# A change to a kernel

A Trainium2 kernel in raw Bass. Each change is traced through the code before it is run; then its result is given, and at the end why.

## The inputs

The reference program's inputs, by name, type and shape:

~~~text
x: float32 [16, 256, 256]
ctx_1024: float32 [16, 256, 256]
g_xattn: float32 [1]
g_ffn: float32 [1]
L0_xattn_w_q: float32 [256, 256]
L0_xattn_b_q: float32 [256]
L0_xattn_w_k: float32 [256, 256]
L0_xattn_b_k: float32 [256]
L0_xattn_w_v: float32 [256, 256]
L0_xattn_b_v: float32 [256]
L0_xattn_w_o: float32 [256, 256]
L0_xattn_b_o: float32 [256]
L0_ffn_conf_w: float32 [8, 256]
L0_ffn_conf_b: float32 [8]
L0_ffn_gate_w: float32 [8, 1024, 256]
L0_ffn_up_w: float32 [8, 1024, 256]
L0_ffn_down_w: float32 [8, 256, 1024]
L0_ffn_wealth: float32 [8]
~~~

## The kernel

This version passes the check below. Parts that the changes do not touch are left out, as marked.

~~~python
import concourse.bass as bass
from concourse import mybir
from contextlib import ExitStack
BATCHES, SEQ, D = 16, 256, 256
HEADS, DK = 16, 16
EXPERTS, INNER = 8, 1024
P = 128
TOKENS = BATCHES * SEQ
HC = D // P
QT = SEQ // P
SLOT = 32
GROUPS = HEADS * SLOT // P
HPG = P // SLOT
STACK = 64
HPP = P // STACK
HPAIRS = HEADS // HPP
SHIFT = 3 * DK
TILE = 256
TT = TILE // P
FIRST = P
REGION = TOKENS + TILE
STAGES = 3
EARLY = 2
KNOWN = 13
ROW = 272
COMB = D
TOKCOL = D + EXPERTS
NFIRST, NCONST = 6, 13
BLOCKS = P // DK // HPP
MISC = 3
IC = INNER // P
PAIRS = IC // 2
WCOLS = 3 * HC * INNER
EPS = 1e-5
FAR = -3.0e38
fp32 = mybir.dt.float32
f32r = mybir.dt.float32r
i32 = mybir.dt.int32
ALU = mybir.AluOpType
ACT = mybir.ActivationFunctionType
AX = mybir.AxisListType
def build_program(nc, x, ctxT, wq, wk, wv, wo, bq, bk, bv, bo, confT, conf_b, wealth, g_attn, g_ffn,
                  gate_T, up_T, down_T, ident, tri, expert_row, expert_no, token_no, ones_at, pick_rows, pad_rows, out):
    disp = nc.dram_tensor("dispatched", [EXPERTS * REGION, ROW], fp32, kind="Internal").ap()
    with ExitStack() as keep:
        def sb(stack, name, shape, dt=fp32):
            return stack.enter_context(nc.sbuf_tensor(name, shape, dt))
        def sem(name):
            return keep.enter_context(nc.semaphore(name))
        stage = [sb(keep, f"stage{i}", [P, WCOLS]) for i in range(EARLY)]
        idn = sb(keep, "idn", [P, P])
        pads = sb(keep, "pads", [P, ROW])
        counts = sb(keep, "counts", [P, EXPERTS], i32)
# ... lines 54 to 59 stand in the diff
        s_padded = [sem("low_experts_padded"), sem("high_experts_padded")]
        third = WCOLS // 3
        def load_third(eng, e, n, to):
            of = (gate_T, up_T, down_T)[n][e % EXPERTS]
            eng.dma_start(to[:, n * third:(n + 1) * third], of).then_inc(s_stage[e % STAGES][n], 16)
# ... lines 65 to 72 stand in the diff
            experts[0](sp, *attention[0](sp))
        @block.tensor
        def _(pe):
            experts[1](pe, *attention[1](pe))
        @block.scalar
        def _(act):
            experts[2](act, *attention[2](act))
        @block.vector
        def _(dve):
# ... lines 82 to 88 stand in the diff
    def wait_ge(self, semaphore, value):
        if not isinstance(value, int):
            self.eng.reg_mov(self.register, value)
            value = self.register
        self.eng.wait_ge(*self.seen)
        self.eng.wait_ge(semaphore, value)
def attention_stage(nc, sb_in, sem, load_third, stage, disp, out, x, ctxT, wq, wk, wv, wo,
                    bq, bk, bv, bo, confT, conf_b, wealth, g_attn, g_ffn, ident, tri,
                    expert_row, expert_no, token_no, ones_at, pick_rows, pad_rows, idn, pads, s_padded, counts, tiles):
    with ExitStack() as own:
        def sb(name, shape, dt=fp32):
            return sb_in(own, name, shape, dt)
        cT = [sb(f"ctxT{i}", [P, HC, SEQ]) for i in range(2)]
        wq_s = sb("wq_s", [P, HC, D])
        wk_s = sb("wk_s", [P, HC, D])
        wv_s = sb("wv_s", [P, HC, D])
        xn = sb("xn", [P, QT, D])
        xT = sb("xT", [P, HC, SEQ])
        dense = {what: sb(f"{what}_dense", [P, HC, SEQ]) for what in "QK"}
        x_all = sb("x_all", [P, BATCHES, QT, D])
        high = {what: sb(f"{what}_high", [P, HC, SEQ], f32r) for what in "QK"}
        rest = {what: sb(f"{what}_rest", [P, HC, SEQ], f32r) for what in "QK"}
        picks = {what: sb(f"picks_{what}", [P, QT, P], f32r) for what in ("Q high", "Q rest", "K high", "K rest")}
        q = [sb(f"queries{i}", [P, HPAIRS, SEQ], f32r) for i in range(2)]
        k = [sb(f"keys{i}", [P, HPAIRS, SEQ], f32r) for i in range(2)]
        probs = [sb(f"probs{i}", [P, HPG, QT, SEQ]) for i in range(2)]
        wo_s = sb("wo_s", [P, HC, D])
        bq_s = sb("bq_s", [P, HC])
        bk_s = sb("bk_s", [P, HC])
        bv_s = sb("bv_s", [P, D])
        bo_s = sb("bo_s", [P, D])
        conf_s = sb("conf_s", [P, HC, EXPERTS])
        cb_s = sb("cb_s", [P, QT, EXPERTS])
        wealth_s = sb("wealth_s", [P, QT, EXPERTS])
        eoff = sb("eoff", [P, QT, EXPERTS])
        eno = sb("eno", [P, QT, EXPERTS])
        tok = sb("tok", [P, BATCHES * QT], i32)
        tri_s = sb("tri_s", [P, P])
        before = sb("before", [P, P], f32r)
# ... lines 128 to 172 left out
        scores = own.enter_context(nc.psum_tensor("scores", [P, HPP * QT, SEQ], fp32))
# ... lines 174 to 176 left out
        names = """x_loaded x_rest_loaded ctx_loaded consts_loaded pads_loaded pads_stored consts_made constants_ready
            misc_written ln_stats ln_chain ln_scaled ln_done ln2_chain ln2_stats ln2_scaled
            ln2_done bias_added q_split k_split high_chain unit_written unit_read first_loaded picks_loaded picks_ready half_made shifted max_scored max_taken pv_done pv_read
            sums_inverted first_rows_padded extra_known x2_stored sigmoid_half_ready route_chain masks_ready second_ready
            rows_chain rows_ready scattered count_chain counted values_made
            scale_chain scale2_chain""".split()
        s = {n: sem(n) for n in names}
        misc_read = [sem(f"misc_read{n}") for n in range(MISC)]
# ... lines 185 to 187 left out
        class Use:
# ... lines 189 to 198 left out
            def free(self, eng, what):
                n, uses = self.place(what)
                if not (isinstance(uses, int) and uses == 0):
# ... lines 202 to 209 left out
        def units_before(b):
            last = isinstance(b, int) and b == BATCHES - 1
            return b * len(UNITS) + (2 * len(STACKS) if not last else len(STACKS))
        def unit(b, what):
            order = [n for n in UNITS if n not in STACKS] if isinstance(b, int) and b >= BATCHES - 2 else UNITS
            return units_before(b) + order.index(what)
        def is_last(b):
            return isinstance(b, int) and b == BATCHES - 1
        def has_two_homes(b):
            return is_last(b)
# ... lines 220 to 238 left out
        ITER14 = Use(without(AHEAD), after_all(full_use(BATCHES - 3)))
# ... lines 240 to 242 left out
        def over_batches(eng, body):
            body(0, 0, ITER0, True, True, False, False)
            body(1, 1, ITER1, True, True, True, False)
            with eng.Fori(1, BATCHES // 2 - 1) as i:
                for b, par in ((i * 2, 0), (i * 2 + 1, 1)):
                    body(b, par, full_use(b), True, True, True, True)
            body(BATCHES - 2, 0, ITER14, False, True, True, True)
            body(BATCHES - 1, 1, ITER15, False, False, True, True)
        def of_batch(b, t):
            return x_all[:, bass.ds(b, 1), t, :].rearrange("p o d -> p (o d)")
        def is_first(b):
            return isinstance(b, int) and b == 0
# ... lines 255 to 263 left out
        def attention_over(eng):
            eng.wait_ge(s["counted"], 1)
            eng.wait_ge(s["second_ready"], BATCHES)
            eng.wait_ge(s["scattered"], BATCHES * 16 * 2 * QT)
            eng.wait_ge(s["x2_stored"], 16 * BATCHES)
        def pad_experts(eng, experts):
            eng.wait_ge(s["pads_loaded"], 16)
            eng.wait_ge(s["counted"], 1)
            for e in experts:
                n = eng.value_load(counts[0:1, e:e + 1], min_val=0, max_val=TOKENS)
                eng.dma_start(disp[bass.ds(n + e * REGION, TILE)].rearrange("(t p) d -> p t d", p=P),
                              pads[:].unsqueeze(1).to_broadcast([P, TT, ROW])).then_inc(s_padded[2 * e // EXPERTS], 16)
        def sync_attention(sp):
            def load_x(b, loaded="x_loaded"):
                sp.dma_start(x_all[:, b], x[b].rearrange("(t p) d -> p t d", p=P)).then_inc(s[loaded], 16)
            def load(of_all, name):
                for to, of in of_all:
                    sp.dma_start(to, of).then_inc(s[name], 16)
            def load_ctx(b, par):
                if not is_first(b):
                    sp.wait_ge(s["ctx_loaded"], b * 16)
                sp.dma_start(cT[par][:], ctxT[bass.ds(b, 1)].rearrange("o (c p) s -> p (o c) s", p=P)).then_inc(s["ctx_loaded"], 16)
            load_x(0)
            first = ((idn[:], ident), (wk_s[:], wk.rearrange("(c p) n -> p c n", p=P)), (bk_s[:], bk),
                     (wq_s[:], wq.rearrange("(c p) n -> p c n", p=P)), (bq_s[:], bq), (ones_row[:], ones_at))
            assert len(first) == NFIRST
            load(first[:1], "first_loaded")
            load_ctx(0, 0)
            load(first[1:], "first_loaded")
            load(((probs[0][:, :, 0, :], pick_rows),), "picks_loaded")
            load_ctx(1, 1)
            sp.wait_ge(s["x_loaded"], 16)
            load_x(1)
            consts = ((wv_s[:], wv.rearrange("(c p) n -> p c n", p=P)), (bv_s[:], bv),
                      (gates[:, 0:1], g_attn), (gates[:, 1:2], g_ffn), (bo_s[:], bo),
                      (wo_s[:], wo.rearrange("(c p) n -> p c n", p=P)),
                      (conf_s[:], confT.rearrange("(c p) n -> p c n", p=P)), (cb_s[:], conf_b),
                      (wealth_s[:], wealth), (eoff[:], expert_row), (eno[:], expert_no),
                      (tri_s[:], tri), (tok[:], token_no))
            assert len(consts) == NCONST
            load(consts, "consts_loaded")
            load(((pads[:], pad_rows),), "pads_loaded")
            def store_shift(b, par, use):
                use.read(sp, "MT")
                for u in range(HPP):
                    row_ = u * STACK + SHIFT
                    sp.dma_start(q[par][row_:row_ + 1].bitcast(fp32), max_rows[u * HPAIRS:(u + 1) * HPAIRS].bitcast(fp32)).then_inc(s["shifted"], 16)
            for b in range(2, BATCHES):
                load_x(b, "x_rest_loaded")
            store_shift(0, 0, PRO1)
            sp.wait_ge(s["pads_loaded"], 16)
            sp.dma_start(out[TOKENS:], pads[:, 0:D]).then_inc(s["pads_stored"], 16)
            for e in range(EARLY):
                sp.dma_start(disp[e * REGION:e * REGION + FIRST], pads[:]).then_inc(s["first_rows_padded"], 16)
            def store_residual(b, use):
                use.read(sp, "WO")
                sp.dma_start(out[bass.ds(b * SEQ, SEQ)].rearrange("(t p) d -> p t d", p=P),
                             x_all[:, bass.ds(b, 1)].rearrange("p o t d -> p (o t) d")).then_inc(s["x2_stored"], 16)
            def body(b, par, use, ahead, nxt, back, late):
# ... lines 323 to 328 stand in the diff
                    store_shift(b + 1, 1 - par, use)
            over_batches(sp, body)
            sp.wait_ge(s["scattered"], KNOWN * 16 * 2 * QT)
            return (lambda: store_residual(BATCHES - 1, EPILOGUE), lambda: pad_experts(sp, range(EXPERTS // 2)))
        def tensor_attention(pe):
            mm = nc.tensor.matmul
            def turn(source, what, use):
                use.free(pe, what)
                for t in range(QT):
                    for c in range(HC):
                        last = nc.tensor.transpose(use.bank(what)[:, c, t * P:(t + 1) * P], source[:, t, c * P:(c + 1) * P], idn[:])
                last.then_inc(s["misc_written"], 1)
            def turn_x(b, use):
                pe.wait_ge(s["ln_done"], b * QT + QT)
                turn(xn, "TX", use)
            def project(weights, source, what, use):
                use.free(pe, what)
                for o in range(HC):
                    for c in range(HC):
                        last = mm(use.bank(what)[:, o, :], weights[:, c, o * P:(o + 1) * P], source[:, c, :], start=c == 0, stop=c == HC - 1)
                last.then_inc(s["misc_written"], 1)
            def project_q(use):
                use.read(pe, "TX")
                project(wq_s, xT, "Q", use)
            def project_k(b, par, use):
                pe.wait_ge(s["ctx_loaded"], b * 16 + 16)
                project(wk_s, cT[par], "K", use)
            def project_v(par, use):
                use.free(pe, "V")
                for t in range(QT):
                    for c in range(HC):
                        last = mm(use.bank("V")[:, t, :], cT[par][:, c, t * P:(t + 1) * P], wv_s[:, c, :], start=c == 0, stop=c == HC - 1)
                last.then_inc(s["misc_written"], 1)
            def write_unit(n):
                if not (isinstance(n, int) and n == 0):
                    pe.wait_ge(s["unit_read"], n)
            def stack(b, what, c, n):
# ... lines 366 to 368 left out
                for i in range(QT):
                    for part, source in (("high", high), ("rest", rest)):
                        for half in range(HPP):
# ... lines 372 to 375 left out
            def max_scores(b, par, pair, units):
# ... lines 377 to 380 left out
                for t in range(QT):
                    for u in range(HPP):
# ... lines 383 to 385 left out
            def turn_maxima(b, use):
                pe.wait_ge(s["max_taken"], b * HPAIRS + HPAIRS)
                use.free(pe, "MT")
                for t in range(QT):
                    last = nc.tensor.transpose(use.bank("MT")[0:HEADS, 0, t * P:(t + 1) * P], max_neg[:, t, :], idn[:])
                last.then_inc(s["misc_written"], 1)
            def score(b, par, pair):
                if pair == 0:
                    pe.wait_ge(s["shifted"], b * (16 * HPP) + 16 * HPP)
                if has_two_homes(b) and pair > 0:
                    if pair == 1:
                        pe.wait_ge(s["max_taken"], BATCHES * HPAIRS)
# ... lines 398 to 401 left out
                for t in range(QT):
                    for u in range(HPP):
# ... lines 404 to 416 left out
            def turn_heads(b, t, use):
# ... lines 418 to 420 left out
                for g in range(GROUPS):
                    last = nc.tensor.transpose(use.bank(f"TO{t}")[:, g // 2, (g % 2) * P:(g % 2 + 1) * P], oS[:, g, t * P:(t + 1) * P], idn[:])
# ... lines 423 to 456 left out
            pe.wait_ge(s["first_loaded"], 16 * NFIRST)
# ... lines 458 to 478 left out
            def body(b, par, use, ahead, nxt, back, late):
# ... lines 480 to 488 left out
                if is_last(b):
# ... lines 490 to 512 left out
                if is_last(b):
# ... lines 514 to 537 left out
            last_batch = BATCHES - 1
# ... lines 539 to 544 left out
            def count_rows():
                pe.wait_ge(s["rows_ready"], BATCHES)
# ... lines 547 to 552 left out
        def scalar_attention(act):
            def exps(b, pair):
# ... lines 555 to 558 left out
                at = pair % 2 * HPP
                nc.scalar.activation(probs[g % 2][:, at:at + HPP].rearrange("p u t s -> p (u t) s"), home(b, pair),
# ... lines 561 to 571 left out
            def norm_x2(b, par):
                act.wait_ge(s["ln2_scaled"], b + 1)
                if not (isinstance(b, int) and b < 2):
# ... lines 575 to 606 left out
            act.wait_ge(s["first_loaded"], 16 * NFIRST)
# ... lines 608 to 658 left out
            def out_of_last():
                read_whole(oT[:], "TN", EPILOGUE)
                second_weight(BATCHES - 2)
            over_batches(act, body)
            return (out_of_last, lambda: norm_x2(BATCHES - 1, (BATCHES - 1) % 2), lambda: read_whole(x2T[:], "TX2", EPILOGUE),
                    lambda: sigmoid(EPILOGUE), lambda: second_weight(BATCHES - 1))
        def vector_attention(dve):
            V = nc.vector
            alone = Alone(dve, "dve_awaited", (s["x_loaded"], 16))
# ... lines 668 to 670 left out
            def stats_x(b):
                if isinstance(b, int) and b < 2:
                    dve.wait_ge(s["x_loaded"], b * 16 + 16)
                else:
                    dve.wait_ge(s["x_rest_loaded"], 16 * (BATCHES - 2))
                if not is_first(b):
                    alone.wait_ge(s["ln_stats"], b)
                link = chain(alone, "ln_chain", QT, b)
                for t in range(QT):
                    link(V.bn_stats(stats[:, t, :], of_batch(b, t)))
                if not is_first(b):
                    alone.wait_ge(s["ln_done"], b * QT)
# ... lines 683 to 692 left out
            def residual(b, use):
# ... lines 694 to 700 left out
                use.read(alone, "WO")
                link = chain(alone, "ln2_chain", QT, b)
# ... lines 703 to 713 left out
            def maxima(b, pair):
                dve.wait_ge(s["max_scored"], b * HPAIRS + (pair + 1))
                to = max_neg[:].rearrange("p t (u n) -> p u t n", u=HPP)[:, :, :, pair]
                V.tensor_reduce(to, maxps[:], AX.X, ALU.max, negate=True).then_inc(s["max_taken"], 1)
            def read_maxima(b, use):
                use.written(dve, "MT")
                if not is_first(b):
                    dve.wait_ge(s["shifted"], b * (16 * HPP))
# ... lines 722 to 810 left out
            def body(b, par, use, ahead, nxt, back, late):
# ... lines 812 to 814 left out
                if is_last(b):
# ... lines 816 to 826 left out
                max_of_next(2)
                if late:
                    first_choice(b - 2)
                max_of_next(3)
                if late:
                    second_choice(b - 2)
                if back:
                    residual(b - 1, use)
                max_of_next(4)
                if late:
                    positions(b - 2, par, use)
                max_of_next(5)
                max_of_next(6)
                max_of_next(7)
                if nxt:
                    read_maxima(b + 1, use)
                if back:
                    read_logits(b - 1, use)
            b = BATCHES - 1
            def out_of_last():
                norm_heads(b, 0, EPILOGUE)
                norm_heads(b, 1, EPILOGUE)
                first_choice(b - 1)
                second_choice(b - 1)
                residual(b, EPILOGUE)
                positions(b - 1, 1 - b % 2, EPILOGUE)
            def route_last():
                read_logits(b, EPILOGUE)
                first_choice(b)
                second_choice(b)
                positions(b, b % 2, EPILOGUE2)
            def count():
                EPILOGUE2.written(dve, "COUNT")
                link = chain(dve, "count_chain", 2, 0)
                link(V.tensor_copy(counts[:], EPILOGUE2.bank("COUNT")[:, 0, 0:EXPERTS]))
                link(V.tensor_scalar(tiles[:], EPILOGUE2.bank("COUNT")[:, 0, 0:EXPERTS], float(TILE - 1 - FIRST), None, ALU.add))
# ... lines 863 to 869 stand in the diff
                alone.wait_ge(s[stats_ready], b + 1)
                link = chain(alone, name, 3, b)
                link(G.tensor_scalar(rstd_[:], mv_[:, :, 1], EPS, None, ALU.add))
                link(G.tensor_tensor(rstd_[:], rstd_[:], minus_half[:], ALU.pow))
                link(G.tensor_tensor(shift_[:], mv_[:, :, 0], rstd_[:], ALU.mult))
                G.tensor_scalar(shift_[:], shift_[:], -1.0, None, ALU.mult).then_inc(s[done], 1)
            def scale_x(b):
                scale_of(b, "scale_chain", "ln_stats", mv, rstd, shift, "ln_scaled")
            def add_bias(b):
                pool.wait_ge(s["ln_done"], b * QT + QT)
                xb = x_all[:, bass.ds(b, 1)].rearrange("p o t d -> p (o t) d")
                G.tensor_tensor(xb, xb, bo_s[:].unsqueeze(1).to_broadcast([P, QT, D]), ALU.add).then_inc(s["bias_added"], 1)
            def split(b, what, use, units):
                use.read(alone, what)
                if not is_first(b):
                    alone.wait_ge(s["unit_written"], units)
                G.tensor_copy(high[what][:], dense[what][:]).then_inc(s["high_chain"], 1)
                alone.wait_ge(s["high_chain"], b * 2 + (1 if what == "K" else 2))
                G.tensor_tensor(rest[what][:], dense[what][:], high[what][:].bitcast(fp32),
                                ALU.subtract).then_inc(s["q_split" if what == "Q" else "k_split"], 1)
            def scatter(b, par):
                alone.wait_ge(s["rows_ready"], b + 1)
                for t in range(QT):
                    for c in range(2):
                        pool.indirect_dma_start(disp, bass.IndirectOffsetOnAxis(posi[:, c, t:t + 1], axis=0),
                                                row[par][:, t, :], None).then_inc(s["scattered"], 16)
            G.memset(minus_half[:], -0.5).then_inc(s["half_made"], 1)
# ... lines 897 to 906 stand in the diff
            pool.wait_ge(s["values_made"], 1)
            add_bias(0)
# ... lines 909 to 927 stand in the diff
                scatter(BATCHES - 1, (BATCHES - 1) % 2)
                pad_experts(pool, range(EXPERTS // 2, EXPERTS))
            over_batches(pool, body)
            scale_of(BATCHES - 1, "scale2_chain", "ln2_stats", mv2, rstd2, shift2, "ln2_scaled")
            return scatter_next_to_last, scatter_last
# ... lines 933 to 939 stand in the diff
        xg = sb("xg", [P, TT, ROW])
        x_early = sb("x_early", [P, HC, EARLY * FIRST])
        silu = [sb(f"silu{i}", [P, 2, TILE]) for i in range(2)]
# ... lines 943 to 962 stand in the diff
        down = [own.enter_context(nc.psum_tensor(f"down{i}", [P, 512], fp32)) for i in range(TT)]
        flip = own.enter_context(nc.psum_tensor("flip", [P, IC // 2, FIRST], fp32))
        attention_over, s = handed["over"], handed["s"]
        s_rows = sem("rows_loaded")
        s_turned = sem("rows_turned")
        s_xhi = sem("x_hi_ready")
        s_xlo = sem("x_lo_ready")
        s_noted = sem("weights_and_tokens_noted")
        s_moved = sem("weights_and_tokens_moved")
        s_pair = sem("gate_up_written")
        s_silu = sem("silu_done")
        s_made = sem("gate_up_empty")
        s_hhi = sem("h_hi_ready")
        s_hlo = sem("h_lo_ready")
        s_flip = sem("h_turned")
        s_flipped = sem("h_turned_read")
        s_down = sem("down_written")
        s_y_rest = sem("down_rest_read")
        s_y = sem("down_read")
        s_added = sem("added")
        s_first_added = sem("first_added")
        s_own_hi = [sem(f"expert{e}_weights_hi") for e in range(EARLY)]
        s_own_split = [[sem(f"expert{e}_weights_split{n}") for n in range(3)] for e in range(EARLY)]
        third = WCOLS // 3
        HALVES = [(0, 0), (1, 0), (0, 1), (1, 1), (2, 0), (2, 1)]
        def part(n, half):
            start = n * third + half * (third // 2)
            return slice(start, start + third // 2)
        def weights(of, mat):
            return of[:, mat * third:(mat + 1) * third].rearrange("p (c n) -> p c n", c=IC if mat == 2 else HC)
        def wait_stage(eng, e, n):
            eng.wait_ge(s_stage[e % STAGES][n], 16 * (e // STAGES + 1))
        ORDER = [*range(EARLY, EXPERTS), *range(EARLY)]
        def splits_before(e):
            return e - EARLY
        def firsts_by(e):
            return e + 1 if e >= EARLY else EXPERTS
        def over_tiles(eng, name, first, rest, before_rest=None):
            r = eng.alloc_register(name)
            eng.reg_mov(r, 0)
            for e in ORDER:
                if e >= EARLY:
                    before = eng.snap(r)
                    first(e, before, before + e)
                count = eng.value_load(tiles[0:1, e:e + 1], min_val=0, max_val=TOKENS // TILE)
                with eng.If(count > 0):
                    if before_rest:
                        before_rest(e, eng.snap(r))
                    with eng.Fori(0, count) as j:
                        done = eng.snap(r)
                        rest(e, j, done, done + firsts_by(e))
                        eng.reg_add(r, r, 1)
            return eng.snap(r)
        def over_tiles_hinted(eng, name, first, rest, before_rest):
            r = eng.alloc_register(name)
            has_rest = eng.alloc_register(name + "_has_rest")
            eng.reg_mov(r, 0)
            for e in ORDER:
                count = eng.value_load(tiles[0:1, e:e + 1], min_val=0, max_val=TOKENS // TILE)
                eng.reg_alu(has_rest, count, 1, op=ALU.min)
                to_branch = eng.mark_branch_hint_location(hint=has_rest)
                if e >= EARLY:
                    before = eng.snap(r)
                    first(e, before, before + e)
                body, end = f"{name}_rest_{e}", f"{name}_end_{e}"
                eng.br_lt(count, 1, on_true=end, on_false=body).branch_hint(to_branch)
                with nc.body(body, valid_engines=[eng.engine]):
                    before_rest(e, eng.snap(r))
                    with eng.Fori(0, count) as j:
                        done = eng.snap(r)
                        rest(e, j, done, done + firsts_by(e))
                        eng.reg_add(r, r, 1)
                nc.switch_bb(end)
# ... lines 1036 to 1041 stand in the diff
            def first(e, r, n):
                sp.wait_ge(s_noted, n)
                if e == EXPERTS // 2:
                    sp.wait_ge(s_padded[1], 16 * (EXPERTS // 2))
                load_rows(e * REGION)
            def rest(e, j, r, n):
                sp.wait_ge(s_noted, n)
                load_rows(j * TILE + (e * REGION + FIRST))
            for e in range(EARLY):
                sp.dma_start(xg[:, e], disp[e * REGION:e * REGION + FIRST]).then_inc(s_rows, 16)
            store_last()
            pad_low()
            sp.wait_ge(s["pads_stored"], 16)
            attention_over(sp)
            sp.wait_ge(s_padded[0], 16 * (EXPERTS // 2))
            done = over_tiles(sp, "sp_count", first, rest)
            sp.wait_ge(s_noted, done + EXPERTS)
            load_rows(0)
        def tensor_experts(pe, turn_last_heads, turn_last_normed, project_last_out, turn_last_x2, last_logits,
                           last_ranks, count_rows):
            mm = nc.tensor.matmul
            def turn_rows(after_load, tiles_turned=1):
                pe.wait_ge(s_rows, after_load)
                for t in range(TT):
                    for c in range(HC):
                        last = nc.tensor.transpose(turned[:, c, t * P:(t + 1) * P], xg[:, t, c * P:(c + 1) * P], idn[:])
                last.then_inc(s_turned, tiles_turned)
            def gate_up(pair, n):
                pe.wait_ge(s_made, n * PAIRS + (pair + 1))
                for mat, bank in ((0, gate[pair % 2]), (1, up[pair % 2])):
                    for i in range(2):
                        cols = slice((2 * pair + i) * P, (2 * pair + i + 1) * P)
                        terms = [(w, r, c) for w, r in ((hi, x_hi), (hi, x_lo), (lo, x_hi)) for c in range(HC)]
                        for m, (w, r, c) in enumerate(terms):
                            last = mm(bank[:, i, :], weights(w, mat)[:, c, cols], r[:, c, :],
                                      start=m == 0, stop=m == len(terms) - 1)
                last.then_inc(s_pair, 1)
            def contract(pair, r_before, n):
# ... lines 1080 to 1089 left out
                if pair == PAIRS - 1:
                    last.then_inc(s_down, 1)
# ... lines 1092 to 1102 left out
            def before_rest(e, r):
                for n in range(3):
                    if e < EARLY:
                        pe.wait_ge(s_own_split[e][n], 2)
                    else:
                        pe.wait_ge(s_split[n], 2 * (splits_before(e) + 1))
            def first_gate_up(e, half, n):
                pe.wait_ge(s_made, n * PAIRS + (half + 1))
                w = stages[e % STAGES]
# ... lines 1112 to 1119 left out
            def flip_h(e, half, n):
                pe.wait_ge(s_made, n * PAIRS + (2 * half + 4))
                pe.wait_ge(s_flipped, 2 * e + half)
                for i in range(IC // 2):
                    last = nc.tensor.transpose(flip[:, i, :], h[half][:].rearrange("p a b -> p (a b)")[:, i * P:(i + 1) * P], idn[:])
                last.then_inc(s_flip, 1)
            def first_contract(e, half, pieces):
                pe.wait_ge(s_flipped, 2 * e + half + 1)
                w = weights(stages[e % STAGES], 2)
# ... lines 1129 to 1132 left out
            def first(e, r, n):
# ... lines 1134 to 1143 left out
                first_contract(e, 1, range(IC // 2)).then_inc(s_down, 1)
            def early_product(e, half, mat):
# ... lines 1146 to 1149 left out
                for c in range(HC):
                    last = mm(early_bank((gate, up)[mat], e, half)[:].rearrange("p a b -> p (a b)"),
                              x_early[:, c, e * FIRST:(e + 1) * FIRST],
                              weights(stages[e], mat)[:, c, half * (INNER // 2):(half + 1) * (INNER // 2)],
# ... lines 1154 to 1156 left out
            def early_flip(e, half):
# ... lines 1158 to 1160 left out
                for i in range(IC // 2):
                    last = nc.tensor.transpose(early_bank(gate, e, 0)[:].rearrange("p a b -> p (a b)")[:, i * P:(i + 1) * P],
                                               h[half][:].rearrange("p a b -> p (a b)")[:, i * P:(i + 1) * P], idn[:])
                last.then_inc(s_flip, 1)
            def early_contract(e, half, pieces):
                wait_stage(pe, e, 2)
                pe.wait_ge(s_flipped, 2 * e + half + 1)
                w = weights(stages[e], 2)
# ... lines 1169 to 1174 left out
            pe.wait_ge(s["unit_read"], handed["units"])
# ... lines 1176 to 1188 left out
            early_contract(0, 1, range(IC // 2)).then_inc(s_down, 1)
# ... lines 1190 to 1200 left out
            early_contract(1, 1, range(IC // 2)).then_inc(s_down, 1)
# ... lines 1202 to 1205 left out
        def scalar_experts(act, out_of_last, norm_last, read_last_x2, last_sigmoid, last_second_weight):
# ... lines 1207 to 1217 left out
            def round_part(e, m, half, done):
                wait_stage(act, e, m)
                nc.scalar.activation(hi[:, part(m, half)], stages[e % STAGES][:, part(m, half)], ACT.Copy).then_inc(done, 1)
            def before_rest(e, r):
                if e < EARLY:
                    act.wait_ge(s_down, r + EXPERTS)
                    for m in range(3):
                        act.wait_ge(s_split[m], 2 * splits_before(EXPERTS))
                    for m, half in HALVES:
                        round_part(e + EXPERTS, m, half, s_own_hi[e])
            def first(e, r, n):
                def round_weights(*halves):
                    for m, half in halves:
                        round_part(e, m, half, s_hi)
# ... lines 1232 to 1239 left out
                act.wait_ge(s_down, n)
# ... lines 1241 to 1270 left out
        def vector_experts(dve, out_of_last, route_last, count):
# ... lines 1272 to 1278 left out
            def next_rows(r, n, firsts):
                dve.wait_ge(s_noted, n + 1)
                dve.wait_ge(s_added, r * (16 * TT) + 16)
                dve.wait_ge(s_first_added, 16 * (firsts - 1))
# ... lines 1283 to 1286 left out
                dve.wait_ge(s_down, n + 1)
# ... lines 1288 to 1303 left out
            def rest_part(e, m, half, done):
                V.tensor_tensor(lo[:, part(m, half)], stages[e % STAGES][:, part(m, half)],
# ... lines 1306 to 1311 left out
            def rest_of_weights(e, *halves):
                for m, half in halves:
                    dve.wait_ge(s_hi, len(HALVES) * splits_before(e) + HALVES.index((m, half)) + 1)
                    rest_part(e, m, half, s_split)
# ... lines 1316 to 1324 left out
                first_h(1)
                rest_of_weights(e, *HALVES[4:])
                next_rows(r, n, e)
                V.tensor_scalar(y[:, 0, :], down[0][:, 0:D], weight[:, 0:1], None, ALU.mult).then_inc(s_y, TT)
            def early_h(e, half):
                if e > 0:
                    dve.wait_ge(s_flipped, 2 * e)
                dve.wait_ge(s_silu, e * PAIRS + (2 * half + 2))
                V.tensor_tensor(h[half][:], silu[half][:], early_bank(up, e, half)[:], ALU.mult).then_inc(s_made, 2)
            def early_y(e):
                dve.wait_ge(s_down, e + 1)
                V.tensor_scalar(y[:, e, :], early_bank(up, e, 0)[:].rearrange("p a b -> p (a b)")[:, 0:D], early_weight[:, e:e + 1],
                                None, ALU.mult).then_inc(s_y, TT)
            out_of_last()
            V.memset(note[:], 0.0).then_inc(s_made, 2)
            dve.wait_ge(s_rows, 16 * EARLY)
            dve.wait_ge(s_xhi, EARLY)
            V.tensor_copy(early_token[:, 0:EARLY], xg[:, 0:EARLY, TOKCOL].bitcast(i32))
            for e in range(EARLY):
                last = V.tensor_copy(early_weight[:, e:e + 1], xg[:, e, COMB + e:COMB + e + 1])
            last.then_inc(s_noted, EARLY)
            early_h(0, 0)
            early_h(0, 1)
            route_last()
            dve.wait_ge(s_noted, EARLY)
            early_y(0)
            count()
            early_h(1, 0)
            early_h(1, 1)
            early_y(1)
            attention_over(dve)
            rest_of_rows(EARLY + 1)
            over_tiles(dve, "dve_count", first, rest, before_rest)
        def gpsimd_experts(pool, scatter_next_to_last, scatter_last):
            alone = Alone(pool, "pool_awaited2", (s_stage[0][0], 16))
            def wait_added(firsts, r, t=0):
# ... lines 1361 to 1391 stand in the diff
                                        y[:, 0, :], None, compute_op=ALU.add).then_inc(s_first_added, 16)
            def rest(e, j, r, n):
                for t in range(TT):
                    pool.wait_ge(s_y, n * TT + (t + 1))
                    wait_added(firsts_by(e), r, t)
                    pool.indirect_dma_start(out, bass.IndirectOffsetOnAxis(token[:, t:t + 1], axis=0),
# ... lines 1398 to 1404 stand in the diff
    import numpy as np
    import concourse.bacc as bacc
    from concourse.bass_utils import run_bass_kernel_spmd
    def a(value):
        return np.asarray(value)
    blocks = P // DK
    heads = [blocks * c + i for c in range(HC) for i in range(blocks)]
    def head_columns(w):
        return np.ascontiguousarray(w.reshape(HEADS, DK, D)[heads].reshape(D, D).T)
    def head_rows(b):
        return np.ascontiguousarray(b.reshape(HEADS, DK)[heads].reshape(HC, P).T)
    def on_partitions(row, repeat=1):
        return np.ascontiguousarray(np.broadcast_to(np.tile(row.reshape(-1), repeat), (P, row.size * repeat)))
    def by_partition(w):
        e, rows, cols = w.shape
        return np.ascontiguousarray(w.transpose(0, 2, 1).reshape(e, cols // P, P, rows).transpose(0, 2, 1, 3).reshape(e, P, -1))
    pad_rows = np.zeros((P, ROW), np.float32)
    pad_rows[:, TOKCOL] = np.arange(TOKENS, TOKENS + P, dtype=np.int32).view(np.float32)
    pick_rows = np.zeros((P, 2, 2, QT, P), np.float32)
    for n, terms in enumerate((((0, 2), (1,)), ((0, 1), (2,)))):
        for part in range(2):
            for i in range(BLOCKS):
                for u in range(HPP):
                    for term in terms[part]:
                        for dim in range(DK):
                            pick_rows[DK * (HPP * i + u) + dim, n, part, i % QT, STACK * u + DK * term + dim] = 1
    ones_at = np.zeros((P, 1), np.float32)
    ones_at[SHIFT::STACK] = 1
    experts = np.arange(EXPERTS, dtype=np.float32)
    arrays = {
        "x": a(x),
        "ctxT": np.ascontiguousarray(a(ctx_1024).transpose(0, 2, 1)),
        "wq": head_columns(a(L0_xattn_w_q)),
        "wk": head_columns(a(L0_xattn_w_k)),
        "wv": np.ascontiguousarray(a(L0_xattn_w_v).T),
# ... lines 1440 to 1454 left out
        "expert_row": on_partitions(experts * REGION, QT),
        "expert_no": on_partitions(experts, QT),
# ... lines 1457 to 1467 left out
    return result.results[0]["out"][:TOKENS].reshape(BATCHES, SEQ, D)
~~~

## The check

Each version is built for the chip and then run in the instruction-level simulator with its race detector on. The run must end, and the outputs must be finite and agree with the reference within bounds. A version can fail by a data race, a semaphore race, a deadlock, NaN or inf, wrong values, a read of memory that it has not written, or a refusal by the build. The simulator fills memory that was never written with NaN and refuses most reads of bytes that still belong to an earlier tile.

## Change 1, to the kernel above

~~~diff
--- before.py
+++ after.py
@@ -54,6 +54,7 @@
         tiles = sb(keep, "tiles", [P, EXPERTS], i32)
         early_weight = sb(keep, "early_weight", [P, 16])
         early_token = sb(keep, "early_token", [P, 16], i32)
+        note = sb(keep, "note", [P, 16])
         s_stage = [[sem(f"stage{b}_loaded{n}") for n in range(3)] for b in range(STAGES)]
         s_split = [sem(f"weights_split{n}") for n in range(3)]
         s_hi = sem("weights_hi")
@@ -65,8 +66,8 @@
         *attention, handed = attention_stage(nc, sb, sem, load_third, stage, disp, out, x, ctxT, wq, wk, wv, wo,
                         bq, bk, bv, bo, confT, conf_b, wealth, g_attn, g_ffn, ident, tri,
                         expert_row, expert_no, token_no, ones_at, pick_rows, pad_rows, idn, pads, s_padded, counts, tiles)
-        experts = expert_stage(nc, sb, sem, load_third, disp, out, idn, tiles, stage, s_stage, s_hi, s_split, s_padded,
-                               early_weight, early_token, handed)
+        *experts, load_ahead = expert_stage(nc, sb, sem, load_third, disp, out, idn, tiles, stage, s_stage, s_hi, s_split, s_padded,
+                               early_weight, early_token, note, handed)
         block = keep.enter_context(nc.Block())
         @block.sync
         def _(sp):
@@ -82,7 +83,7 @@
             experts[3](dve, *attention[3](dve))
         @block.gpsimd
         def _(pool):
-            experts[4](pool, *attention[4](pool))
+            experts[4](pool, *attention[4](pool, load_ahead))
 class Alone:
     def __init__(self, eng, name, seen):
         self.eng, self.seen, self.register = eng, seen, eng.alloc_register(name)
@@ -323,6 +324,8 @@
                 if ahead:
                     sp.wait_ge(s["misc_written"], use.before)
                     load_ctx(b + 2, par)
+                if is_last(b):
+                    sp.wait_ge(s["x2_stored"], 16 * (BATCHES - 2))
                 if back:
                     store_residual(b - 1, use)
                 if nxt:
@@ -863,7 +866,7 @@
                 V.tensor_single_scalar(tiles[:], tiles[:], TILE.bit_length() - 1, ALU.arith_shift_right).then_inc(s["counted"], 1)
             over_batches(dve, body)
             return out_of_last, route_last, count
-        def gpsimd_attention(pool):
+        def gpsimd_attention(pool, load_ahead):
             G = nc.gpsimd
             alone = Alone(pool, "pool_awaited", (s["half_made"], 1))
             def scale_of(b, name, stats_ready, mv_, rstd_, shift_, done):
@@ -897,10 +900,6 @@
             pool.wait_ge(s["half_made"], 1)
             scale_x(0)
             scale_x(1)
-            pool.wait_ge(s["first_loaded"], 16 * NFIRST)
-            pool.wait_ge(s["ctx_loaded"], 32)
-            for n in range(3):
-                load_third(pool, 0, n, stage[0])
             pool.wait_ge(s["consts_loaded"], 16 * NCONST)
             pool.wait_ge(s["consts_made"], 2)
             G.tensor_scalar(bo_s[:], bo_s[:], tg[:, 0:1], None, ALU.mult).then_inc(s["values_made"], 1)
@@ -909,19 +908,28 @@
             add_bias(1)
             pool.wait_ge(s["first_rows_padded"], 16 * EARLY)
             def body(b, par, use, ahead, nxt, back, late):
+                if isinstance(b, int) and b >= BATCHES - 2:
+                    pool.wait_ge(s["shifted"], (b + 1) * (16 * HPP))
+                    if b == BATCHES - 2:
+                        for n in range(3):
+                            load_third(pool, 0, n, stage[0])
+                    else:
+                        pool.wait_ge(s["x2_stored"], 16 * (BATCHES - 2))
+                        load_ahead(pool)
                 if ahead:
                     scale_x(b + 2)
                     split(b + 2, "K", use, units_before(b) + (UNITS.index("K1") + 1 - len(UNITS)))
                 if back:
                     scale_of(b - 1, "scale2_chain", "ln2_stats", mv2, rstd2, shift2, "ln2_scaled")
+                if isinstance(b, int) and b == BATCHES - 2:
+                    for n in range(3):
+                        load_third(pool, 1, n, stage[1])
                 if ahead:
                     split(b + 2, "Q", use, units_before(b))
                 if late:
                     scatter(b - 2, par)
                 if ahead:
                     add_bias(b + 2)
-                if isinstance(b, int) and b in (0, 1, BATCHES - 2):
-                    load_third(pool, 1, min(b, 2), stage[1])
             def scatter_next_to_last():
                 scatter(BATCHES - 2, BATCHES % 2)
             def scatter_last():
@@ -933,7 +941,7 @@
         handed = dict(over=attention_over, s=s, units=units_before(BATCHES - 1) + sum(n not in STACKS for n in UNITS))
         return sync_attention, tensor_attention, scalar_attention, vector_attention, gpsimd_attention, handed
 def expert_stage(nc, sb_in, sem, load_third, disp, out, idn, tiles, stage, s_stage, s_hi, s_split, s_padded,
-                 early_weight, early_token, handed):
+                 early_weight, early_token, note, handed):
     with ExitStack() as own:
         def sb(name, shape, dt=fp32):
             return sb_in(own, name, shape, dt)
@@ -943,20 +951,23 @@
         h = [sb(f"h{i}", [P, 2, TILE]) for i in range(2)]
         hT = [sb(f"hT{i}", [P, IC // 2, FIRST]) for i in range(2)]
         y = sb("y", [P, TT, D])
+        sb("gap0", [P, 176])
         stages = stage + [sb(f"stage{i}", [P, WCOLS]) for i in range(EARLY, STAGES)]
+        sb("gap1", [P, 32])
         x_full = sb("x_full", [P, HC, FIRST])
         x_hi = sb("x_hi", [P, HC, TILE], f32r)
         x_lo = sb("x_lo", [P, HC, TILE], f32r)
         y_rest = sb("y_rest", [P, TT, D])
         h_hi = sb("h_hi", [P, IC, TILE], f32r)
+        sb("gap2", [P, 224])
         split = sb("w_split", [P, 2, WCOLS], f32r)
         hi, lo = split[:, 0, :], split[:, 1, :]
+        sb("gap3", [P, 32])
         h_lo = sb("h_lo", [P, IC, TILE], f32r)
         weight = sb("weight", [P, TT])
         token = sb("token", [P, TT], i32)
         noted_weight = sb("noted_weight", [P, TT])
         noted_token = sb("noted_token", [P, TT], i32)
-        note = sb("note", [P, 4])
         gate = [own.enter_context(nc.psum_tensor(f"gate{i}", [P, 2, TILE], fp32)) for i in range(2)]
         up = [own.enter_context(nc.psum_tensor(f"up{i}", [P, 2, TILE], fp32)) for i in range(2)]
         turned = own.enter_context(nc.psum_tensor("turned", [P, HC, TILE], fp32))
@@ -1036,6 +1047,9 @@
             return eng.snap(r)
         def early_bank(of, e, half):
             return of[(e + half) % 2]
+        def load_slot(pool, e):
+            for n in range(3):
+                load_third(pool, e, n, stages[e % STAGES])
         def sync_experts(sp, store_last, pad_low):
             def load_rows(first_row):
                 sp.dma_start(xg[:], disp[bass.ds(first_row, TILE)].rearrange("(t p) d -> p t d", p=P)).then_inc(s_rows, 16)
@@ -1361,31 +1375,30 @@
                 alone.wait_ge(s_added, r * (16 * TT) + 16 * (t + 1))
                 pool.wait_ge(s_first_added, 16 * (firsts - 1))
             def load_weights(e):
-                for n in range(3):
-                    load_third(pool, e, n, stages[e % STAGES])
+                load_slot(pool, e)
             scatter_next_to_last()
-            pool.wait_ge(s["x2_stored"], 16 * BATCHES)
-            load_weights(EARLY)
             scatter_last()
             def add_early(e, done):
                 pool.wait_ge(s_y, e * TT + TT)
                 pool.indirect_dma_start(out, bass.IndirectOffsetOnAxis(early_token[:, e:e + 1], axis=0),
                                         y[:, e, :], None, compute_op=ALU.add).then_inc(done, 16)
             pool.wait_ge(s["pads_stored"], 16)
+            pool.wait_ge(s["x2_stored"], 16 * BATCHES)
             add_early(0, s_added)
-            pool.wait_ge(s_down, 1)
+            pool.wait_ge(s_added, 16)
+            add_early(1, s_first_added)
+            pool.wait_ge(s_down, EARLY)
+            pool.wait_ge(s_rows, 16 * EARLY + 16)
             load_weights(EARLY + 1)
-            pool.wait_ge(s_added, 16)
-            pool.wait_ge(s_down, 2)
-            load_weights(EARLY + 2)
-            add_early(1, s_first_added)
             attention_over(pool)
             def first(e, r, n):
-                if e > EARLY:
-                    alone.wait_ge(s_down, n)
+                alone.wait_ge(s_down, n)
+                if e == EARLY:
+                    pool.wait_ge(s_rows, 16 * EARLY + 32)
+                else:
                     for m in range(3):
                         pool.wait_ge(s_split[m], 2 * splits_before(e))
-                    load_weights(e + STAGES - 1)
+                load_weights(e + STAGES - 1)
                 pool.wait_ge(s_y, n * TT + TT)
                 wait_added(e, r)
                 pool.indirect_dma_start(out, bass.IndirectOffsetOnAxis(token[:, 0:1], axis=0),
@@ -1398,7 +1411,8 @@
                                             y[:, t, :], None, compute_op=ALU.add).then_inc(s_added, 16)
             done = over_tiles(pool, "pool_count", first, rest)
             wait_added(EXPERTS, done)
-        return sync_experts, tensor_experts, scalar_experts, vector_experts, gpsimd_experts
+        return (sync_experts, tensor_experts, scalar_experts, vector_experts, gpsimd_experts,
+                lambda pool: load_slot(pool, EARLY))
 def kernel(x, ctx_1024, g_xattn, g_ffn, L0_xattn_w_q, L0_xattn_b_q, L0_xattn_w_k, L0_xattn_b_k,
            L0_xattn_w_v, L0_xattn_b_v, L0_xattn_w_o, L0_xattn_b_o, L0_ffn_conf_w, L0_ffn_conf_b,
            L0_ffn_gate_w, L0_ffn_up_w, L0_ffn_down_w, L0_ffn_wealth):
~~~

### Trace

1. The hunks in order.
 - `note` moves into the `keep` stack as `[P, 16]`.
 - `expert_stage` returns a sixth item, `load_ahead`, passed to the pool's attention function.
 - SP in the last batch waits `x2_stored >= 16*(BATCHES-2)` before `store_residual(14)`.
 - The pool loses its early loads of `stage[0]`, with the waits on `first_loaded` and `ctx_loaded`.
 - Pool bodies 14 and 15 gain waits on `shifted`; body 14 loads experts 0 and 1, body 15 loads expert 2. The old thirds of `stage[1]` go.
 - Expert SBUF gains `gap0` to `gap3`; `load_slot` is added.
 - The pool's expert prologue is reordered; loads of experts 3 and 4 gain `s_rows` waits, and 4 moves into `first(2)`.

2. Plumbing. `*experts, load_ahead = expert_stage(...)` takes six items, so `experts[0..4]` keep their meaning. `load_slot` closes over `stages`, defined above it. `early_weight, early_token, note, handed` match in call and signature. `V.memset(note[:], 0.0)` writes the kept tensor, which no attention tensor shares. This closes.

3. Where does `stages[2]` lie? Attention's tensors ahead of `x_all` are two `cT` (4096 bytes per partition), three weights (6144), `xn` and `xT` (4096), two `dense` (4096): 18432. `x_all` spans 18432 to 51200, 2048 per batch. Expert tensors ahead of the stage are `xg` 2176, `x_early` 2048, `silu` 4096, `h` 4096, `hT` 4096, `y` 2048: 18560, plus `gap0` 704 gives 19264. With WCOLS = 6144 (24576 bytes) the stage ends at 43840. Inside `x_all` that is 832 to 25408: batches 0 to 12. The load during body 15 therefore overwrites `x_all` while attention still runs.

4. Are batches 0 to 12 dead at that load? SP's body b stores b-1, so `16*(BATCHES-2)` = 224 stands for stores 0 to 13. Could store 14's early increments fill the count? The Trainium skill's DMA page warns that DMAs sharing a semaphore can do this. SP's new line waits 224 before it issues store 14, so only the first fourteen stores can meet the pool's wait. DRAM stores no longer read those bytes.

5. Other readers of those batches: the normalisation of batch 12. Pool body 14 ran `scatter(12)`, which waits `rows_ready >= 13`; rows are published after the normalised data and choices of batch 12. `add_bias(15)` was in body 13, and earlier bias writes precede their residuals. The full internals of `norm_x2` and `positions` are left out, but the printed ordering puts their results before `rows_ready`. Batch 13 starts at 26624, beyond the stage. Closed on the printed lines.

6. Can the `shifted` waits be met by wrong increments? Body 14 wants 15*32 = 480, batches 0 to 14. `read_maxima(15)` waits `shifted >= 15*32` before writing `max_rows`, and SP issues shift 15 after that. Body 15 wants 512, everything. No later increment can substitute.

7. Do those waits close a cycle? Shift 14 is issued in SP body 13, after DVE body 13, whose Q and K for batch 14 come from pool body 12. Shift 15 comes from SP body 14 after `read_maxima(15)`; its splits were in pool body 13. Store 13 follows DVE's `residual(13)` in body 14, with no pool work of body 15. Pool `scale_of(13)` precedes the wait of body 15. SP's 224 depends only on stores it already issued. No cycle.

8. Removed waits. `first_loaded` and `ctx_loaded` guarded nothing the pool itself reads: `split` reads `dense` through `use.read`, `add_bias` waits `ln_done`, and constants keep `consts_loaded`. `stage[0]` and `stage[1]` are kept tensors, read by PE after `wait_stage`. The old code filled most of them earlier, so later loading only delays. The third 2 load of `stage[1]` stays in body 14, though now ahead of `scatter(12)`; no printed line makes another use of that memory.

9. Early arrival of expert 2 removes one order that held `round_part`'s write of `hi` until all residuals are stored. `hi` is now at 60224 to 84800: with x_full ending 44992, `x_hi` 47040, `x_lo` 49088, `y_rest` 51136, `h_hi` 59328, `gap2` 896. Attention's `picks` begin at 59392, `q` spans 63488 to 79872, `k[0]` 79872 to 88064. ScalarE reaches the expert rounding after its own batch 15 exponentials, which wait for PE's scores, so PE has finished reading `q` and `k` there. `lo`, written by DVE through `rest_of_weights`, sits behind `attention_over(dve)`. The exact place of ScalarE's first rounding is left out.

10. The pool prologue. `scatter_last` still includes `pad_experts`, which waits `counted`; DVE's `count()` needs only `early_y(0)`. Then `add_early(0)` waits `x2_stored` 256, `s_added` 16 precedes `add_early(1)`, and that needs `s_y` 4 from `early_y(1)`, which needs `s_down` 2. Neither needs a later weight load. Both additions to `out` stay ordered.

11. `s_rows >= 48` is the third row load, SP's `first(2)`. It needs `s_noted` 2, `attention_over(sp)`, `s_padded[0]`: the pool has already issued all scatters and its pads. `s_rows >= 64` is the fourth, either `rest(2,0)` with n = 0+3 or `first(3)` with n = 3, so it always exists. It needs `s_noted` 3. DVE runs `rest_of_rows(EARLY + 1)` before its tile loop, and expert 2's weights are loaded; nothing there needs expert 4. The noting line itself is left out. A fifth load needs a further note, so cannot fill 64 early.

12. Slot sequence: loads 0, 1, 2, 3, then `first(2)` loads 4, `first(3)` loads 5, up to `first(7)` loading 9. Slots are 0,1,2,0,1,2 and so on, matching `16*(e//STAGES+1)`. Slot 0 is refilled after `s_down` 2 and slot 1 likewise.

13. The riskiest access is the DMA into `stages[2]` over `x_all`; SP's added 224 wait, the pool's 224 wait and `scatter(12)`'s `rows_ready` close it. The remaining doubt is in omitted ScalarE and DVE lines. No printed line gives a failure, so the forecast is a pass.

Verdict before the run: it passes the check (chance of passing: 80 in 100).

### Result

The version passed the check. It also gave the right result on a Trainium2 chip.

## Why change 1 passed

A near version read memory that it had not written, or went out of bounds:

~~~text
RuntimeError: Attempt to read data for sbuf tensor before (id: 50) accessed memory that's potentially conflicting with
  - note (line 47, 
~~~

From that version to this one:

~~~diff
--- before.py
+++ after.py
@@ -55,4 +55,5 @@
         early_weight = sb(keep, "early_weight", [P, 16])
         early_token = sb(keep, "early_token", [P, 16], i32)
+        note = sb(keep, "note", [P, 16])
         s_stage = [[sem(f"stage{b}_loaded{n}") for n in range(3)] for b in range(STAGES)]
         s_split = [sem(f"weights_split{n}") for n in range(3)]
@@ -67,5 +68,5 @@
                         expert_row, expert_no, token_no, ones_at, pick_rows, pad_rows, idn, pads, s_padded, counts, tiles)
         *experts, load_ahead = expert_stage(nc, sb, sem, load_third, disp, out, idn, tiles, stage, s_stage, s_hi, s_split, s_padded,
-                               early_weight, early_token, handed)
+                               early_weight, early_token, note, handed)
         block = keep.enter_context(nc.Block())
         @block.sync
@@ -941,5 +942,5 @@
         return sync_attention, tensor_attention, scalar_attention, vector_attention, gpsimd_attention, handed
 def expert_stage(nc, sb_in, sem, load_third, disp, out, idn, tiles, stage, s_stage, s_hi, s_split, s_padded,
-                 early_weight, early_token, handed):
+                 early_weight, early_token, note, handed):
     with ExitStack() as own:
         def sb(name, shape, dt=fp32):
@@ -951,5 +952,5 @@
         hT = [sb(f"hT{i}", [P, IC // 2, FIRST]) for i in range(2)]
         y = sb("y", [P, TT, D])
-        sb("gap0", [P, 192])
+        sb("gap0", [P, 176])
         stages = stage + [sb(f"stage{i}", [P, WCOLS]) for i in range(EARLY, STAGES)]
         sb("gap1", [P, 32])
@@ -968,5 +969,4 @@
         noted_weight = sb("noted_weight", [P, TT])
         noted_token = sb("noted_token", [P, TT], i32)
-        note = sb("note", [P, 4])
         gate = [own.enter_context(nc.psum_tensor(f"gate{i}", [P, 2, TILE], fp32)) for i in range(2)]
         up = [own.enter_context(nc.psum_tensor(f"up{i}", [P, 2, TILE], fp32)) for i in range(2)]
~~~

The easiest place to break is `V.memset(note[:], 0.0)`. DVE runs it right after `out_of_last()` and before `route_last()`, with attention still in progress. The line that keeps it right is `note = sb(keep, "note", [P, 16])`, which gives `note` bytes that no attention tensor shares.

In the near version `note` was the last expert SBUF tensor. Adding up the printed sizes without padding, it sat at 117792 to 117808 bytes past the shared start of the two stages. Attention's `before` sits at 117712 to 118224, so the memset landed inside it. The message names exactly this pair: a read of `before` in memory conflicting with `note`. The reading instruction is in left-out lines, likely the ranking of the last batch. The rule, that the simulator refuses most reads under the old name of bytes taken over by another tensor, comes from the message and the check.

The kernel before the change also had `note` among the expert tensors. Without the four gaps, 1920 bytes, it lay at 115872, inside `bo_s`, whose last printed reader is `add_bias(15)` in pool body 13. The gaps moved it onto `before`.

The 16 kept columns cost 64 bytes, and `gap0` going from 192 to 176 returns them, so later expert tensors keep their addresses.

The trace in hindsight. The forecast was right. Step 2 decided the real point, "the kept tensor, which no attention tensor shares", but in one line and without computing what the old place would have hit. Step 13 named the DMA into `stages[2]` as the riskiest access instead; its 224 wait does hold, and the byte sums of steps 3 and 9 recount correctly.

Step 10 is false in "`count()` needs only `early_y(0)`": `count` also begins with `EPILOGUE2.written(dve, "COUNT")`, and DVE reaches it after `route_last()`. No cycle follows from that.

Steps 5, 9 and 11 rested partly on left-out ScalarE, DVE and noting lines. The simulator run settles those doubts for its own check, and the chip run gave the right result.

To carry over. When gaps shift a stage's overlaid SBUF tensors, recompute which earlier tensor lies under each one written before the earlier stage ends, here `note`, and check that tensor's last reader.
